# A change to a kernel

A Trainium2 kernel in raw Bass. Each change is traced through the code before it is run; then its result is given, and at the end why.

## The inputs

From the reference program:

~~~python
kernel_name = 'mk_conv_preact_d2_conv_nhwc256_9af07e'
~~~

The reference program's inputs, by name, type and shape:

~~~text
x: float32 [16, 112, 112, 256]
L0_conv_kernel: float32 [3, 3, 256, 1]
L1_conv_ca_w1: float32 [16, 256]
L1_conv_ca_w2: float32 [256, 16]
L1_conv_lsa_w: float32 [7, 7, 2, 1]
L1_conv_A: float32 [1, 16]
L1_conv_d_w: float32 [1, 1]
L1_conv_d_b: float32 [1]
L1_conv_B_w: float32 [16, 1]
L1_conv_B_b: float32 [16]
L1_conv_C_w: float32 [16, 1]
L1_conv_C_b: float32 [16]
L1_conv_bn_gamma: float32 [256]
L1_conv_bn_beta: float32 [256]
~~~

## The kernel

This version passes the check below. Parts that the changes do not touch are left out, as marked.

~~~python
import concourse.bass as bass
from concourse import mybir
from contextlib import ExitStack
def binary_conv_then_gated_ssm_block(
    nc: bass.Bass,
    x_d: bass.AP,
    conv_k_d: bass.AP,
    w1_d: bass.AP,
    w2_d: bass.AP,
    lsa_d: bass.AP,
    A_d: bass.AP,
    d_w_d: bass.AP,
# ... lines 13 to 20 left out
):
# ... lines 22 to 29 left out
    P = 128
    NB, H, W, C = x_d.shape
    HW = H * W
    NJ = C // P
    GS = C // 32
    RS = 16
    NS = H // RS
    SP = RS * W
    NT = SP // P
    TG = NT // 2
    TP = TG * P
    RT = TP // W
    HB = RT // 2 * W
    NTILE = NS * NJ * 2
# ... lines 44 to 49 left out
    assert XL * 2 ** 16 == PACK * (SPREAD - 1)
    ROUND = 1.5 * 2 ** 23 * PACK
    KS, PAD = 7, 3
    NST = A_d.shape[1]
    NRED = w1_d.shape[2]
    GI = min(P // NST, NB)
    NGRP = NB // GI
# ... lines 57 to 59 left out
    assert HW % TC == 0 and YW % W == 0
    NQB = -(-NT // 4)
    EPS = 1e-5
    assert HB * 2 == TP and NT % 2 == 0 and NB % GI == 0
    x1_d = nc.dram_tensor("x1_scratch", (NB, P, 2 * NS, NJ, TP), fp32, kind="Internal").ap()
    feat_d = nc.dram_tensor("feat_scratch", (2, NB, HW), fp32, kind="Internal").ap()
    ssm_d = nc.dram_tensor("ssm_scratch", (NGRP, 3, GI, HW), fp32, kind="Internal").ap()
# ... lines 67 to 70 left out
    with ctx:
        def sb(name, shape, dt=fp32):
            return ctx.enter_context(nc.sbuf_tensor(name, shape, dt))
# ... lines 74 to 77 left out
        xt = sb("xt", [P, 2 * NS, NJ, TP])
        last_unit = sb("last_unit", [P, NJ, 2, TP])
# ... lines 80 to 82 left out
        xm = [stage[:, 3 * SP + b * TP:3 * SP + (b + 1) * TP] for b in range(2)]
# ... lines 84 to 95 left out
        SQ = TP // 4
        srow = [hsum[:, SP // 2 + b * 2 * SQ:SP // 2 + (b + 1) * 2 * SQ].rearrange("p (a n) -> p a n", a=2)
                for b in range(2)]
        scratch = sb("scratch", [P, 4 * TP], fp16)
        packed = [scratch[:, 2 * b * TP:2 * (b + 1) * TP].bitcast(i32) for b in range(2)]
# ... lines 101 to 104 left out
        ident = sb("ident", [P, P])
        groups = sb("groups", [P, P])
        over_c = sb("over_c", [P, 32])
        NCNT = 16
        assert NS + 9 <= NCNT
        counts = sb("counts", [P, NJ, NCNT])
        pair_counts = sb("pair_counts", [P, NJ, 2, NCNT])
        weighted = sb("weighted", [P, NJ, 2, NCNT])
        coef = sb("coef", [P, NJ, 2, NCNT])
# ... lines 114 to 117 left out
        w1 = sb("w1", [P, NJ, NRED])
        w2 = sb("w2", [NRED, C])
        xsum_p = sb("xsum_p", [P, NJ, 2 * NS])
        xsum_2 = sb("xsum_2", [P, 2, NJ])
        mean_low = sb("mean_low", [P, NJ])
        x1max_p = sb("x1max_p", [P, NJ, 2 * NS])
        x1sq_p = sb("x1sq_p", [P, NJ, NS])
        xsum = sb("xsum", [P, 2, NJ])
        mean0 = sb("mean0", [P, 2, NJ])
        st = sb("st", [P, 16, NJ])
        fc_in = sb("fc_in", [P, NJ, 2])
        hid2 = sb("hid2", [NRED, 2])
        hid = sb("hid", [NRED, 1])
# ... lines 131 to 137 stand in the diff
        psum = pb("psum", [P, 8 * 512])
        bank = [psum[:, b * 1024:(b + 1) * 1024] for b in range(4)]
        turn = bank[0:2]
        tile_ps = bank[2]
        max_ps = [bank[3][:, 0:512], bank[3][:, 512:1024]]
        grp_ps = tile_ps[:, 1008:1008 + NJ]
        x_strips = x_d.rearrange("b h w c -> b (h w) c")
        out_strips = out_d.rearrange("b h w c -> b (h w) c")
        NU = H2 // RT
        assert NU == NS and NTILE == 4 * NU and NU >= 4
        def unit_px(u, part):
            p0 = part * H2 * W + u * TP
            return p0, p0 + TP
# ... lines 151 to 171 left out
        states = sb("states", [P, GI])
# ... lines 173 to 186 left out
        evacuated = sem("evacuated")
# ... lines 188 to 210 left out
        hid_in = sem("hid_in")
# ... lines 212 to 218 left out
        maxed = sem("maxed")
        sum_out = [sem(f"sum_out{b}") for b in range(2)]
        max_turned = sem("max_turned")
        reduced = sem("reduced")
        summed = sem("summed")
        averaged = sem("averaged")
        rows_turned = sem("rows_turned")
        rows_made = sem("rows_made")
# ... lines 227 to 241 left out
        def tile(n):
            u = (n // 4 - 1) % NU
            return (u, n % 2, n // 2 % 2) if n >= NTILE - 4 else (u, n // 2 % 2, n % 2)
        def pair_of(n):
            u, part, _ = tile(n)
            return (2 * u + part + 2) % NP
        def place_of(g):
            if g < NP:
                return g % 5, g // 5 + 1
            b = (g - NP) % 3
            return b, (NP + 4 - b) // 5 + (g - NP) // 3 + 1
        def place_before(g):
            if g < NP:
                return g - 5
            return g - 3 if g >= NP + 3 else NP - 1 - (NP - 1 - (g - NP)) % 5
        def pair_turned(g):
            i, k = divmod(g, NP)
# ... lines 259 to 265 stand in the diff
            return i < NB - 2 and 2 <= c < 10
        def halves_done(i, c):
            return 8 * i + c - 1
        first_ring = (tile_ps, turn[0], turn[1])
        def turns(b, ring, n):
            return (n + ring - 1 - b) // ring
        KP = P // GI
        NQ = HW // KP
        R = GI * NST
        KR = 2 * GI
        RQ = 32
        KW = RQ + KR
        ND, NROW = 3, 2
        ND1, NROW1 = 4, 4
        WQ = W + KS - 1
        GW = GI * W
        BW = SP // 4
        BR = BW // W
        assert BR * W == BW
# ... lines 285 to 293 left out
        assert NF + 2 * FP <= 3 * SP
        low_fp = NF + FP + FP // 2
        assert low_fp + NQ <= NF + 2 * FP and 4 * NQ <= 4 * TP and 5 * NQ <= 4 * SP
        px = [[spare[:, k * NQ:(k + 1) * NQ] for k in range(4)] + [stage[:, low_fp:low_fp + NQ]],
              [xcf[0][:, k * NQ:(k + 1) * NQ] for k in range(4)] + [xcf[1][:, 0:NQ]]]
        assert NGRP == 2 and 4 * NQ <= 2 * SP
# ... lines 300 to 304 left out
        assert 2 * (WS + KW + 32 + R) <= NJ * HP * WP
# ... lines 306 to 309 left out
        assert NROW * TC + 2 * YW <= 4 * TP
        s_out = [hsum[0:H, k * GW:(k + 1) * GW] for k in range(2)]
        s_map = hsum[0:H, 0:GW]
        assert 2 * GW <= SP
# ... lines 314 to 316 left out
        assert NROW * TC + 2 * YW + 3 * GW // 2 <= 4 * TP
# ... lines 318 to 324 left out
        def store_last(eng, part, q):
            r0, r1 = part_rows(part)
            for a in range(BR):
                eng.dma_start(gate_d[0, r0 // BR:r1 // BR, q, a * W:(a + 1) * W],
                              split[1][r0 + a:r1:BR, q, (GI - 1) * W:GI * W]).then_inc(last_out[min(q, 1)], 16)
        def store_gates(eng, k, i0, i1):
            eng.wait_ge(split_made, 2 * k + 1)
            p0 = (k * GI + i0 + 1) % NB
# ... lines 333 to 337 left out
        def load_y(eng, k, q, part=None):
            r0, r1 = (0, H) if part is None else part_rows(part)
            done = k * NCG + r1 // (TC // W)
            for b in range(2):
                eng.wait_ge(y_out[b], 16 * turns(b, 2, done))
# ... lines 343 to 345 left out
            for a in range(ya):
                eng.dma_start(y_in[q][r0 + a:r1:ya, :].rearrange("h (b w) -> h b w", w=W),
                              y_d[k, r0 // ya:r1 // ya, q * GI:(q + 1) * GI, a * W:(a + 1) * W]
# ... lines 349 to 381 left out
        assert GI == 2 * IB
# ... lines 383 to 394 left out
        def small_ps(i):
            return tile_ps if i < NB - 1 else turn[1]
        def store_px(sp, g, k, t):
            sp.dma_start(ssm_d[g, k, :, :].rearrange("i (k n) -> (i k) n", k=KP), t).then_inc(ssm_out[g], 16)
        def load_m(sp, g, t):
            sp.dma_start(t, feat_d[0, g * GI:(g + 1) * GI, :].rearrange("b (k n) -> (b k) n", k=KP)).then_inc(feat_in, 16)
        def load_features(sp, g):
            for k in range(2):
                sp.dma_start(fpad[k][:, g * GI:(g + 1) * GI, PAD:PAD + W],
                             feat_d[k, g * GI:(g + 1) * GI, :].rearrange("b (h w) -> h b w", w=W)).then_inc(conv_in, 16)
# ... lines 405 to 423 left out
        def load_spread(sp, n):
# ... lines 425 to 429 left out
            sp.dma_start(place[:, 0:w],
                         ssm_d[g, 2, :, c0:c0 + w].rearrange("i (o t) -> o i t", o=1).broadcast_to(
                             [NST, GI, w])).then_inc(done, 16)
# ... lines 433 to 488 left out
        def evac_y(act, n):
# ... lines 490 to 492 left out
            nc.scalar.activation(yrow[n % 2], y_ps(n), ACT.Identity).then_inc(y_evac, 1)
        def spread(pe, n):
# ... lines 495 to 501 left out
            for q, (q0, q1) in enumerate(halves_of(w)):
                r0 = q * RQ
                last = nc.tensor.matmul(dx_ps(n)[0:R, q0:q1], sel_dx[r0:r0 + KR, :],
                                        place[r0:r0 + KR, 0:q1 - q0], start=True, stop=True)
            last.then_inc(dx_made, 1)
        def read_out(pe, n):
# ... lines 508 to 510 left out
            for q in range(4):
                last = nc.tensor.matmul(y_ps(n)[32 * q:32 * (q + 1), :], w_y,
                                        hs[n % 2][:, q * YW:(q + 1) * YW], start=True, stop=True)
            last.then_inc(y_made, 1)
        def convolve(g, b, k):
            dw, f = divmod(k, 2)
            i0 = g * GI + b * IB
# ... lines 518 to 521 left out
        with nc.Block() as block:
            @block.sync
            def _(sp):
                def load_x(g):
# ... lines 526 to 533 left out
                    sp.dma_start(xin[b], x_strips[i, p0:p1, :].rearrange("(p t) c -> p t c", t=TG)
                                 ).then_inc(x_in[b], 16)
                def load_g(i, c):
                    for j in range(NJ):
                        sp.wait_ge(stored[c % NU][j], (i + 1) * 16)
                    if i == 0 and c == 0:
                        sp.wait_ge(bands_out, 16)
                    if i * NP + c >= 4:
                        sp.wait_ge(maxed, i * NP + c - 3)
                        sp.wait_ge(summed, i * NP + c - 3)
                    sp.dma_start(xg[ring(i, c)], x1_d[i, :, c, :, :]
                                 ).then_inc(g_in[ring(i, c)], 16)
                def store(i, u, j):
                    sp.wait_ge(added, i * NTILE + 4 * u + 2 * j + 2)
                    sp.dma_start(x1_d[i, :, u:2 * NU:NU, j, :], unit(i, j, u)).then_inc(stored[u][j], 16)
# ... lines 549 to 555 stand in the diff
                                 ).then_inc(feats_out, 16)
                sp.dma_start(kraw[:], conv_k_d).then_inc(kraw_in, 16)
                for g in range(5):
                    load_x(g)
                for dst, src in ((w1, w1_d), (w2, w2_d), (gammas, gamma_d), (betas, beta_d)):
                    sp.dma_start(dst[:], src).then_inc(params_in, 16)
                sp.dma_start(lsa[:, :], lsa_d.broadcast_to([H, KS * KS * 2])).then_inc(lsa_in, 16)
                for g in range(5, NP + 3):
                    load_x(g)
                sp.wait_ge(band_steps, KS * 2 * KS)
                sp.dma_start(bands_d, bands0.rearrange("p d k h -> p (d k h)")).then_inc(bands_out, 16)
                def first_group(h):
                    if h == 0:
# ... lines 569 to 575 stand in the diff
                    if h == 2:
                        for j in range(NJ):
                            sp.wait_ge(stored[NU - 1][j], 16 * (NB - 1))
                        sp.wait_ge(squared, (NB - 1) * NP)
                        load_m(sp, 0, px[0][0])
                    if h == 11:
                        for k, t, n in ((2, 4, 6), (1, 3, 7), (0, 2, 8)):
                            sp.wait_ge(delta_steps, n)
                            store_px(sp, 0, k, px[0][t])
                def image(i):
                    for h in range(NP):
                        if h >= 2:
                            load_x((i + 1) * NP + h + 1)
# ... lines 589 to 615 left out
                    if n + NROW < NCG:
                        load_rows(sp, n + NROW)
                    if n + ND < NCG:
                        load_spread(sp, n + ND)
                    if n >= 1:
                        store_y(sp, n - 1)
                    if n >= 3 and n % 2:
                        sums_out(NB - 1, (n - 3) // 2)
                store_y(sp, NCG - 1)
                sums_out(NB - 1, NS - 1)
                max_out(NB - 1)
                for u in range(NU):
                    for j in range(NJ):
# ... lines 629 to 635 stand in the diff
                steps(nc.gpsimd.memset(ident[:, :], 0.0))
                steps(nc.gpsimd.affine_select(out=ident[:, :], in_=ident[:, :], compare_op=ALU.not_equal, fill=1.0,
                                              base=0, pattern=[[-1, P]], channel_multiplier=1))
                steps(nc.gpsimd.memset(groups[:, :], 1.0))
                view = groups[:, :].rearrange("p (g c) -> p g c", c=GS)
                steps(nc.gpsimd.affine_select(out=view, in_=view, compare_op=ALU.is_ge, fill=0.0,
                                              base=0, pattern=[[-GS, P // GS], [0, GS]], channel_multiplier=1))
                steps(nc.gpsimd.affine_select(out=view, in_=view, compare_op=ALU.is_ge, fill=0.0,
                                              base=GS - 1, pattern=[[GS, P // GS], [0, GS]], channel_multiplier=-1))
                steps(nc.gpsimd.memset(picks, 1.0))
                view = picks.rearrange("p (b c) -> p b c", c=P)
                steps(nc.gpsimd.affine_select(out=view, in_=view, compare_op=ALU.is_ge, fill=0.0,
                                              base=0, pattern=[[-3, 4], [0, P]], channel_multiplier=1))
# ... lines 649 to 660 left out
                for src, col in ((A_d[0, :], 0), (B_w_d[:, 0], 1), (B_b_d, 2), (C_w_d[:, 0], 3), (C_b_d, 4)):
                    for i in range(GI):
                        pool.dma_start(scol[i:P:GI, col:col + 1],
# ... lines 664 to 667 left out
                pool.wait_ge(turned, NB * NTILE)
                nc.gpsimd.memset(fpad[0], 0.0).then_inc(pads_made, 1)
                nc.gpsimd.memset(fpad[1][:, 0:GI, :], 0.0).then_inc(pads_made, 1)
                pool.wait_ge(ssm_out[0], 48)
                pool.wait_ge(delta_steps, 8)
                nc.gpsimd.memset(fpad[1][:, GI:NB, :], 0.0).then_inc(pads_made, 1)
            @block.scalar
            def _(act):
                nc.scalar.preload_act_table_set("natural_log_exp_and_others")
                for b in range(2):
                    act.sem_inc(sum_out[b], 1)
                def evacuate(i, n):
# ... lines 680 to 684 left out
                    act.wait_ge(turned, i * NTILE + n + 1)
                    dst = unit_part(i, j, u, part).rearrange("c (p t) -> c p t", t=TG)
                    src = (turned_ps(n) if i else first_ring[n % 3])[:, 0:TP].rearrange("c (t p) -> c p t", t=TG)
                    nc.scalar.activation(dst, src, ACT.Identity, scale=XL if part else 1.0,
                                         accum_out=xsum_p[:, j, 2 * u + part:2 * u + part + 1]).then_inc(evacuated, 1)
                def pack(i, k, first):
                    u, j = divmod(k, NJ)
                    act.wait_ge(convolved, i * (NU * NJ) + k + 1)
                    if not (first and k < 2):
                        act.wait_ge(added, i * NTILE + 2 * k - 2)
                    nc.scalar.activation(packed[k % 2].rearrange("p (b n) -> p b n", b=2),
                                         banks(turn[k % 2], HB), ACT.Identity, bias=border[:, j:j + 1], scale=SPREAD
                                         ).then_inc(conv_packed, 1)
                def square(i, u, j, first):
                    act.wait_ge(added, i * NTILE + 4 * u + 2 * j + 2)
                    if not (first and u == 0 and j == 0):
# ... lines 701 to 704 left out
                def inverse_deviation(i):
# ... lines 706 to 709 left out
                    nc.scalar.activation(par_of(i)[:, 0:NJ], small_ps(i)[:, 1000:1000 + NJ], ACT.Identity,
                                         scale=-1.0 / GS).then_inc(shift_made, 1)
                def hidden(i):
                    act.wait_ge(hid_made, i + 1)
                    nc.scalar.activation(hid2[:, :], small_ps(i)[0:NRED, 960:962], ACT.Relu, accum_out=hid[:, 0:1]).then_inc(hid_in, 1)
                def gate_exp(i):
                    act.wait_ge(gexp_in, i + 1)
                    nc.scalar.activation(st[:, 12, :], st[:, 11, :], ACT.Exp).then_inc(gexp_made, 1)
                def apply_gate(i, c, resident=False):
# ... lines 719 to 721 left out
                    if resident:
                        act.wait_ge(maxed, i * NP + c - 3)
                        act.wait_ge(summed, i * NP + c - 3)
                    else:
                        act.wait_ge(g_in[b], 16 * ring_turns(i, c))
                    src = xt[:, c, 0, :] if resident else xg[b][:, 0, :]
                    ins = nc.scalar.activation(xg[b][:, 0, :], src, ACT.Identity, bias=gbias[:, i % 2, 0:1],
                                               scale=gate_scale(i, 0))
                    if not halved(i, c):
                        src = xt[:, c, 1, :] if resident else xg[b][:, 1, :]
                        ins = nc.scalar.activation(xg[b][:, 1, :], src, ACT.Identity,
                                                   bias=gbias[:, i % 2, 1:2], scale=gate_scale(i, 1))
                    ins.then_inc(gated, 1)
# ... lines 735 to 746 stand in the diff
                evacuate(1, 0)
                def image(i):
                    first, more, channels = i == 0, i + 1 < NB, i >= 1
# ... lines 750 to 760 stand in the diff
                            evacuate(i + 1, NTILE - 2)
                            evacuate(i + 1, NTILE - 1)
                        if h == 1 and channels:
                            hidden(i - 1)
                        if (at := strip_at(i, h, 5)) and h >= 1:
# ... lines 766 to 772 stand in the diff
                        if h == NP - 2 and more:
                            evacuate(i + 1, NTILE - 4)
                        if last:
                            if i + 2 < NB:
                                evacuate(i + 2, 0)
                            square(i, NU - 1, 1, first)
                            if more and channels:
# ... lines 780 to 787 stand in the diff
                            delta_log(act, 0)
                    inverse_deviation(i)
                for i in range(NB):
                    image(i)
                hidden(NB - 1)
                apply_gate(NB - 2, 11)
                average(NB - 2, 9)
                gate_exp(NB - 1)
                apply_gate(NB - 2, 12)
                average(NB - 2, 10)
                apply_gate(NB - 2, 13)
                average(NB - 2, 11)
                act.wait_ge(sel_turned, 1)
                nc.scalar.activation(sel_dx, sel_ps[0:KW, 0:R], ACT.Identity).then_inc(sel_made, 1)
                apply_gate(NB - 1, 0, True)
                act.wait_ge(s_made, 2)
                for b in range(2):
                    ins = nc.scalar.activation(s_map[:, b * IB * W:(b + 1) * IB * W], s_ps[b], ACT.Identity)
                ins.then_inc(s_raw, 1)
                average(NB - 2, 12)
                act.wait_ge(p2_params, 16 * (5 * GI + 2))
# ... lines 809 to 821 left out
            def _(dve):
# ... lines 823 to 829 left out
                for j in range(NJ):
                    for t in range(9):
                        steps(nc.vector.tensor_scalar(taps[:, j, t, :], ident[:, :], kval[:, j, t:t + 1], None, ALU.mult))
# ... lines 833 to 846 left out
                k0 = coef[:, :, 0, NCNT - 1]
# ... lines 848 to 870 left out
                def sums_of_x(i):
                    dve.wait_ge(evacuated, i * NTILE + NTILE)
# ... lines 873 to 911 left out
                def count_step(i, k):
# ... lines 913 to 918 left out
                    if k == 0:
                        ins = nc.vector.tensor_scalar(low, counts[:, :, :], 1.0 / PACK, -TP / 2 / PACK, ALU.mult, ALU.add)
# ... lines 921 to 925 left out
                    elif k == 3:
                        ins = nc.vector.tensor_tensor(weighted[:, :, :, :], pair_counts[:, :, :, :], coef[:, :, :, :],
                                                      ALU.mult)
                    else:
                        ins = nc.vector.tensor_reduce(convsum[:, :], weighted[:, :, :, :].rearrange("p j a k -> p j (a k)"),
# ... lines 931 to 943 left out
                def image_sums(i):
                    steps = Steps(dve, st_steps, i * ST_STEPS)
                    dve.wait_ge(added, i * NTILE + NTILE)
# ... lines 947 to 949 left out
                    assert steps.n == ST0
                def image_squares(i):
# ... lines 952 to 955 left out
                    assert steps.n == ST1
                def image_variance(i):
# ... lines 958 to 965 left out
                    assert steps.n == ST2
                def attention_inputs(i):
# ... lines 968 to 980 left out
                    assert steps.n == ST3
                def gate_argument(i):
                    steps = Steps(dve, st_steps, i * ST_STEPS + ST0 + ST1 + ST2 + ST3)
                    dve.wait_ge(gate_made, i + 1)
                    steps(nc.vector.tensor_scalar(st[:, 11, :], small_ps(i)[:, 980:980 + NJ], -1.0, 80.0, ALU.mult, ALU.min))
                    dve.sem_inc(gexp_in, 1)
                    assert steps.n == ST5
                def image_gate(i):
# ... lines 989 to 996 left out
                    assert steps.n == ST6
                def gate_half(i, c):
                    b = ring(i, c)
                    if c == 2:
                        dve.wait_ge(st_steps, (i + 1) * ST_STEPS)
                    dve.wait_ge(g_in[b], 16 * ring_turns(i, c))
                    nc.vector.tensor_scalar(xg[b][:, 1, :], xg[b][:, 1, :], gate_scale(i, 1), gbias[:, i % 2, 1:2], ALU.mult, ALU.add
                                            ).then_inc(gated_1, 1)
                def max_halves(i, c):
                    dve.wait_ge(gated, i * NP + c + 1)
                    if halved(i, c):
                        dve.wait_ge(gated_1, halves_done(i, c))
                    if c >= 2:
                        dve.wait_ge(max_turned, i * NRED_STEPS + 2 * (c - 1))
                    b = ring(i, c)
# ... lines 1012 to 1024 stand in the diff
                sums_of_x(0)
                mean_of_x(0)
                for h in range(4):
                    make_signs(0, h % 2, h // 2)
                def image(i):
# ... lines 1030 to 1039 stand in the diff
                            reduce_blocks(*at)
                        if h < 2:
                            far_row(i, j)
                            make_signs(i, u + 2, j)
                        add_convolution(i, u, j)
                        if h == 9:
                            edge_counts(i)
                        if h == 10:
                            count_step(i, 0)
                        if h == 11:
                            count_step(i, 1)
                            count_step(i, 2)
                        if h == 12:
                            count_step(i, 3)
                        if h == 2 and channels:
                            image_gate(i - 1)
                        if i == NB - 1 and h in (4, 5, 7, 8, 9, 10):
                            if h == 4:
                                dve.wait_ge(p2_params, 16 * (5 * GI + 2))
# ... lines 1059 to 1062 left out
                    if more:
# ... lines 1064 to 1070 left out
                    if more:
                        make_signs(i + 1, 0, 1)
                    image_variance(i)
                    if more:
# ... lines 1075 to 1081 left out
                nc.vector.tensor_reduce(states[:, :], ident[:, :].rearrange("p (s i) -> p i s", i=GI), AX, ALU.add
                                        ).then_inc(weights_made, 1)
                nc.vector.memset(w_y[:, 2 * GI:32], 0.0).then_inc(weights_made, 1)
                nc.vector.memset(w_dx, 0.0).then_inc(weights_made, 1)
                dve.wait_ge(weights_made, 3)
                for ins in (
                        *(nc.vector.tensor_scalar(w_dx[:, q * RQ + k * GI:q * RQ + (k + 1) * GI], states[:, :],
                                                  scol[:, 1 + k:2 + k], None, ALU.mult)
                          for q in range(2) for k in range(2)),
                        nc.vector.tensor_scalar(w_y[:, 0:GI], states[:, :], scol[:, 3:4], None, ALU.mult),
                        nc.vector.tensor_scalar(w_y[:, GI:2 * GI], states[:, :], scol[:, 4:5], None, ALU.mult)):
# ... lines 1093 to 1095 left out
                gate_argument(NB - 1)
# ... lines 1097 to 1102 left out
                assert NCG == NP
# ... lines 1104 to 1109 left out
            def _(pe):
                pe.wait_ge(consts_made, 2)
                def turn_tile(i, n):
                    u, part, j = tile(n)
                    g = i * NP + pair_of(n)
                    b, times = place_of(g)
                    if j == 0:
                        pe.wait_ge(x_in[b], 16 * times)
                    if i == 0:
                        if n >= 3:
                            pe.wait_ge(evacuated, n - 2)
                    elif n == NTILE - 2:
                        pe.wait_ge(conv_packed, i * NP - 1)
                    elif n == 0:
                        pe.wait_ge(mean_steps, 2 * i)
                    else:
# ... lines 1126 to 1133 stand in the diff
                                                  xin[b][:, t, j * P:(j + 1) * P], ident[:, :])
                    ins.then_inc(turned, 1)
                def group_sums(i):
                    pe.wait_ge(xsum_made, i + 1)
                    nc.tensor.matmul(grp_ps, groups[:, :], xsum[:, i % 2, :], start=True, stop=True).then_inc(grp_made, 1)
                def stat_sums(i):
                    pe.wait_ge(sums_made, i + 1)
                    if i + 2 < NB:
                        pe.wait_ge(evacuated, (i + 2) * NTILE + 1)
                    nc.tensor.matmul(small_ps(i)[:, 1000:1000 + 2 * NJ], groups[:, :], st[:, 0:2, :].rearrange("p a j -> p (a j)"),
                                     start=True, stop=True).then_inc(st_made, 1)
                def hidden(i):
                    pe.wait_ge(fc_in_made, i + 1)
# ... lines 1147 to 1149 left out
                def gate(i):
                    pe.wait_ge(hid_in, i + 1)
                    for j in range(NJ):
                        ins = nc.tensor.matmul(small_ps(i)[:, 980 + j:981 + j], w2[:, j * P:(j + 1) * P], hid[:, :],
                                               start=True, stop=True)
                    ins.then_inc(gate_made, 1)
                def channel_sums(i, c):
                    pe.wait_ge(gated, i * NP + c + 1)
                    if halved(i, c):
                        pe.wait_ge(gated_1, halves_done(i, c))
                    for j in range(NJ):
                        for q in range(4):
                            ins = nc.tensor.matmul(sum_ps(c)[32 * q:32 * (q + 1), :], over_c[:, :],
                                                   xg[ring(i, c)][:, j, q * SQ:(q + 1) * SQ],
                                                   start=j == 0, stop=j == NJ - 1)
                    ins.then_inc(summed, 1)
# ... lines 1166 to 1172 stand in the diff
                        for t in range(4 * q, min(4 * q + 4, TG)):
                            ins = nc.tensor.transpose(max_ps[q][:, (t - 4 * q) * P:(t - 4 * q + 1) * P],
                                                      xm[c % 2][:, t * P:(t + 1) * P],
                                                      ident[:, :])
                        ins.then_inc(max_turned, 1)
                for n in range(NTILE):
                    turn_tile(0, n)
                pe.wait_ge(consts_made, 14)
                group_sums(0)
# ... lines 1182 to 1188 stand in the diff
                    if h == 6:
                        pe.wait_ge(gexp_in, NB - 1)
                        pe.wait_ge(bands_in, 16)
                        pe.wait_ge(conv_in, 32)
                    spatial_products((h - 6) * 3 // 2, (h - 5) * 3 // 2)
                def spatial_products(m0, m1):
                    for m in range(m0, m1):
                        b, k = m % 2, m // 2
                        last = convolve(0, b, k)
                        if k == 2 * KS - 1:
                            last.then_inc(s_made, 1)
                def channels_late(i, c):
                    pe.wait_ge(averaged, i * NP + c - 1)
                    channel_sums(i, c)
                    blocks_back(i, c)
                def image(i):
                    first, more, channels = i == 0, i + 1 < NB, i >= 1
                    last = NP - 1
                    if more and not first:
                        turn_tile(i + 1, 0)
                    for h in range(NP):
                        u, j = divmod(h, NJ)
                        pe.wait_ge(signs_made, i * NP + sign_at(u if u == 0 else min(u + 1, NU - 1), j) + 1)
                        if not (first and h < 2):
                            pe.wait_ge(conv_packed, i * NP + h - 1)
                        if strip_at(i, h, 6):
                            pe.wait_ge(averaged, (i - 1) * NP + h - 5)
                        def tap(b, t):
                            dh, dw = divmod(t, 3)
                            r = u * RT + b * (RT // 2) + dh
                            return nc.tensor.matmul(turn[h % 2][:, b * 512:b * 512 + HB], taps[:, j, t, :],
                                                    signs[:, j, r:r + RT // 2, dw:dw + W], start=t == 0, stop=t == 8)
                        if u == 0:
                            for t in range(9):
                                tap(0, t)
# ... lines 1224 to 1230 stand in the diff
                                if t == 4 and h == 0 and channels:
                                    stat_sums(i - 1)
# ... lines 1233 to 1243 stand in the diff
                                tap(0, t)
                                ins = tap(1, t)
# ... lines 1246 to 1252 stand in the diff
                        at = strip_at(i, h, 5)
                        if h == last and more:
                            if at:
                                blocks_back(*at)
                            turn_tile(i + 1, NTILE - 2)
                            turn_tile(i + 1, NTILE - 1)
                        if at:
                            if h == last and more:
                                pe.wait_ge(evacuated, (i + 2) * NTILE - 1)
                                channel_sums(*at)
                            else:
                                if h >= 1:
# ... lines 1265 to 1272 stand in the diff
                        group_sums(i + 1)
                        if channels:
                            pe.wait_ge(conv_packed, i * NP + NP)
                            channel_sums(i - 1, 9)
                    else:
                            stat_sums(i)
                for i in range(NB):
                    image(i)
                spatial_products(12, 16)
                hidden(NB - 1)
                channels_late(NB - 2, 9)
                gate(NB - 1)
                spatial_products(16, 19)
# ... lines 1286 to 1289 left out
                nc.tensor.transpose(sel_ps[0:KW, 0:R], w_dx, ident[:, :]).then_inc(sel_turned, 1)
# ... lines 1291 to 1306 left out
        assert NB % 2 == 0
# ... lines 1308 to 1317 left out
        def broadcast_gate(dst, s):
            for b in range(4):
                last = nc.tensor.matmul(dst[:, b, :], picked[:, b * P:(b + 1) * P],
                                        gate_rows[:, s * BW:(s + 1) * BW], start=True, stop=True)
            return last
        def halves(t):
            return t.rearrange("p (a n) -> p a n", a=2)
        def quarters(t):
            return halves(t).rearrange("p a (b n) -> p a b n", b=2)
        def slot_quarters(s, j):
            return slots[s][:, :, j, :].rearrange("p a (b n) -> p a b n", b=2)
        def gate_quarters(t):
            return t.rearrange("p (a b) n -> p a b n", a=2)
        curs = sb("curs", [P, 2, 2 * NJ])
# ... lines 1332 to 1338 stand in the diff
        u_made3 = sem("u_made3")
        cur_made3 = sem("cur_made3")
        squared3 = sem("squared3")
        first_u = sem("first_u")
        reduced3 = sem("reduced3")
        bn_steps = sem("bn_steps")
        bn_var = sem("bn_var")
        bn_ln = sem("bn_ln")
        bn_exp = sem("bn_exp")
        gate_ps3 = [banks(psum[:, b * 2048:(b + 1) * 2048], BW) for b in range(2)]
        U3, Q3 = 3, 4
        with nc.Block() as block:
            @block.sync
            def _(sp):
# ... lines 1353 to 1387 left out
                def step(it, more):
                    for n in range(NN):
                        if n < NS or more:
# ... lines 1391 to 1399 left out
            def _(pool):
                load_y(pool, 0, 1)
                load_y(pool, 1, 1, 0)
                store_gates(pool, 0, 0, GI)
# ... lines 1404 to 1410 left out
                store_gates(pool, 1, 0, GI - 1)
# ... lines 1412 to 1452 left out
            def _(dve):
# ... lines 1454 to 1456 left out
                def join_y(n, k, r0, r1):
# ... lines 1458 to 1461 left out
                    steps(nc.vector.tensor_tensor(y0, y0, fpad[0][r0:r1, k * GI:(k + 1) * GI, PAD:PAD + W], ALU.mult))
# ... lines 1463 to 1523 left out
                steps(nc.vector.tensor_tensor(wsum[:, :, 0:NJ], bnsum[:, :, 0:NJ], scales, ALU.mult))
                steps(nc.vector.tensor_tensor(wsum[:, :, NJ:2 * NJ], bnsum[:, :, NJ:2 * NJ], scales, ALU.mult))
                steps(nc.vector.tensor_tensor(wsum[:, :, NJ:2 * NJ], wsum[:, :, NJ:2 * NJ], scales, ALU.mult))
                steps(nc.vector.tensor_reduce(bn[:, 0:2, :].rearrange("p a j -> p (a j)"),
                                              wsum[:, :, :].rearrange("p b k -> p k b"), AX, ALU.add))
# ... lines 1529 to 1547 left out
            def _(pe):
                def spatial_products(m0, m1):
                    for m in range(m0, m1):
                        b, k = m % 2, m // 2
                        last = convolve(1, b, k)
                        if k == 2 * KS - 1:
                            last.then_inc(s_made, 1)
# ... lines 1555 to 1583 left out
        E4, W4, X4, T4 = 3, 1, 2, 2 * TG
# ... lines 1585 to 1587 left out
        assert 2 * (x2_at + NJ * SP) <= NJ * HP * WP
# ... lines 1589 to 1592 left out
        with nc.Block() as block:
            @block.sync
            def _(sp):
                for s in range(NS):
                    sp.sem_inc(arrived4[s], 32)
                def step(it, more):
                    for n in range(NN):
                        h, s = divmod(n, NS)
                        if n < NS or more:
                            sp.wait_ge(x2_made, it * (2 * NN) + 2 * (n + 1) + X4)
                            load_slot(sp, arrived4, image_at(it, h + 1), place(it, h + 1), s)
                        sp.wait_ge(staged, it * (NN * TG) + (n + 1) * TG + E4)
# ... lines 1605 to 1614 left out
            def _(pe):
# ... lines 1616 to 1622 left out
                def step(it, more):
                    for n in range(NN):
                        if n + 2 < NN or more:
                            spread(it, n + 2)
                        pe.wait_ge(x2_made, it * (2 * NN) + 2 * (n + 1) + X4)
                        for k in range(TG):
                            if k != 3:
                                pe.wait_ge(staged, it * (NN * TG) + n * TG + (k if k > 3 else k + 1))
                            for v in range(2):
                                for j in range(NJ):
                                    block_in = x2[n % 2][:, j, :].rearrange("c (p t) -> c t p", t=NT)[:, 2 * k + v, :]
                                    last = nc.tensor.transpose(
                                        out_ps[k % 4][:, v * C + j * P:v * C + (j + 1) * P], block_in, ident[:, :])
                            last.then_inc(turned4, 1)
# ... lines 1637 to 1642 left out
            def _(act):
# ... lines 1644 to 1655 left out
                def step(it, more):
                    for n in range(NN):
                        if n + 1 < NN or more:
                            relu(it, n + 1)
                        act.wait_ge(written[n % 2], it * (16 * NS) + 16 * (n // 2) + W4)
                        for k in range(TG):
                            act.wait_ge(turned4, it * (NN * TG) + n * TG + k + 1 + T4)
                            nc.scalar.activation(outs[n % 2][:, 2 * k:2 * k + 2, :].rearrange("p t c -> p (t c)"),
                                                 out_ps[k % 4], ACT.Identity).then_inc(staged, 1)
# ... lines 1665 to 1670 left out
            def _(dve):
# ... lines 1672 to 1688 left out
                def step(it, more):
                    for n in range(NN):
                        first = isinstance(it, int) and it == 0 and n == 0
                        if not first and (n + 1 < NN or more):
                            make_u(it, n + 1)
                        for j in range(NJ):
                            dve.wait_ge(relu_made, it * (2 * NN) + 2 * n + j + 1)
                            if j == 0:
                                dve.wait_ge(turned4, it * (NN * TG) + (n - 1) * TG + T4)
                            nc.vector.tensor_tensor(halves(x2[n % 2][:, j, :]), halves(xc[n % 2][:, j, :]),
                                                    slots[n % NS][:, :, j, :], ALU.add).then_inc(x2_made, 1)
                        if first:
# ... lines 1701 to 1737 left out
~~~

## The check

Each version is built for the chip and then run in the instruction-level simulator with its race detector on. The run must end, and the outputs must be finite and agree with the reference within bounds. A version can fail by a data race, a semaphore race, a deadlock, NaN or inf, wrong values, a read of memory that it has not written, or a refusal by the build. The simulator fills memory that was never written with NaN and refuses most reads of bytes that still belong to an earlier tile. The race detector takes semaphore waits and drains, with what follows from them, as order. Queue order serves between TensorE's matmuls and transposes, except in the row-tile case below; on another engine it does not order a compute instruction's write after an earlier compute instruction's read, whatever the distance. It also counts as data races, when nothing orders them, two engines on one PSUM bank and 32-partition quadrant, reads included; two matmuls from different row tiles of one tiling mode into one bank and quadrant; and two Pool instructions in which different Q7 cores both read or both write the same 16 partitions, the cores being counted from each operand's start partition. A wait on an engine's compute instruction covers its earlier compute instructions. Most reads of SBUF or PSUM bytes last written under another tensor's name are refused, padding included.

## Change 1, to the kernel above

~~~diff
--- before.py
+++ after.py
@@ -131,7 +131,7 @@
         gbias = sb("gbias", [P, 2, NJ])
         par = sb("par", [P, NB, 2 * NJ])
         bnsum = sb("bnsum", [P, NB, 2 * NJ])
-        pmax = sb("pmax", [P, 2 * NS * TG])
+        pmax = sb("pmax", [P, 2, 2 * NS * TG])
         pmax_rows = sb("pmax_rows", [2 * NS * TG, P])
         gammas = sb("gammas", [P, NJ])
         betas = sb("betas", [P, NJ])
@@ -259,7 +259,10 @@
             return i * NTILE + (2 * k + 2 if k < NP - 2 else k + NP + 1)
         def pair(k):
             return (k - 2) % NP
-        rows_ps = max_ps[1][0:2 * NS * TG, 384:384 + P]
+        def rows_ps(i):
+            if i < NB - 3:
+                return tile_ps[0:2 * NS * TG, TP:TP + P]
+            return max_ps[1][0:2 * NS * TG, 384:384 + P]
         def turned_ps(n):
             return turn[0] if n == NTILE - 2 else tile_ps
         def halved(i, c):
@@ -549,7 +552,7 @@
                 def sums_out(i, s):
                     sp.wait_ge(averaged, i * NP + 2 * s + 2)
                     sp.dma_start(feat_d[0, i, s * SP:(s + 1) * SP].rearrange("(a q n) -> q a n", a=2, q=4),
-                                 srow[s % 2][0:P:32, :, :]).then_inc(sum_out[s % 2], 16)
+                                 srow[(i * NS + s) % 2][0:P:32, :, :]).then_inc(sum_out[(i * NS + s) % 2], 16)
                 def max_out(i):
                     sp.wait_ge(rows_made, i + 1)
                     sp.dma_start(feat_d[1, i, :].rearrange("(b p) -> b p", p=P), pmax_rows[:, :]
@@ -569,7 +572,7 @@
                         sp.wait_ge(turned, NB * NTILE)
                         sp.wait_ge(feats_out, 16 * GI + 1)
                         for b in range(2):
-                            sp.wait_ge(sum_out[b], 16 * GI * turns(b, 2, NS) + 1)
+                            sp.wait_ge(sum_out[b], 16 * turns(b, 2, GI * NS) + 1)
                         sp.dma_start(bands_flat, bands_d).then_inc(bands_in, 16)
                         sp.wait_ge(pads_made, 2)
                         load_features(sp, 0)
@@ -629,7 +632,7 @@
                         sp.wait_ge(stored[u][j], 16 * NB)
                 sp.wait_ge(feats_out, 16 * NB + 1)
                 for b in range(2):
-                    sp.wait_ge(sum_out[b], NB * 16 * turns(b, 2, NS) + 1)
+                    sp.wait_ge(sum_out[b], 16 * turns(b, 2, NB * NS) + 1)
             @block.gpsimd
             def _(pool):
                 steps = Steps(pool, consts_made, 0)
@@ -735,12 +738,13 @@
                 def max_rows(i):
                     act.wait_ge(rows_turned, i + 1)
                     act.wait_ge(feats_out, i * 16 + 1)
-                    nc.scalar.activation(pmax_rows[:, :], rows_ps, ACT.Identity).then_inc(rows_made, 1)
+                    nc.scalar.activation(pmax_rows[:, :], rows_ps(i), ACT.Identity).then_inc(rows_made, 1)
                 def average(i, c):
-                    s, b = c // 2, c // 2 % 2
+                    g = i * NS + c // 2
+                    b = g % 2
                     act.wait_ge(summed, i * NP + c + 1)
                     if c % 2 == 0:
-                        act.wait_ge(sum_out[b], i * (16 * turns(b, 2, NS)) + 16 * (s // 2) + 1)
+                        act.wait_ge(sum_out[b], 16 * (g // 2) + 1)
                     nc.scalar.activation(srow[b][:, c % 2, :], sum_ps(c), ACT.Identity).then_inc(averaged, 1)
                 for n in range(NTILE):
                     evacuate(0, n)
@@ -750,11 +754,13 @@
                     for h in range(NP):
                         u, j = divmod(h, NJ)
                         last = h == NP - 1
+                        if h == 2 and channels:
+                            gate_exp(i - 1)
                         if 2 <= h < NP - 1 and more:
                             evacuate(i + 1, 2 * h - 2)
                         if last and more:
                             evacuate(i + 1, NTILE - 3)
-                        if h == 5 and i >= 2:
+                        if i >= 2 and h == (6 if more else 5):
                             max_rows(i - 2)
                         pack(i, h, first)
                         if last and more:
@@ -766,7 +772,7 @@
                             average(*at)
                         if h >= 2 and not last and more:
                             evacuate(i + 1, 2 * h - 1)
-                        if h == 0 and more:
+                        if h == (1 if channels else 0) and more:
                             evacuate(i + 1, 1)
                         if h >= 1:
                             square(i, (h - 1) // NJ, (h - 1) % NJ, first)
@@ -780,8 +786,6 @@
                                 average(i - 1, 9)
                         if at := strip_at(i, h, 3):
                             apply_gate(*at)
-                        if h == 1 and channels:
-                            gate_exp(i - 1)
                         if i == NB - 1 and h == 6:
                             delta_exp(act, 0)
                         if i == NB - 1 and h == 8:
@@ -1012,13 +1016,12 @@
                     nc.vector.tensor_tensor(xm[c % 2], xg[b][:, 0, :], xg[b][:, 1, :], ALU.max
                                             ).then_inc(maxed, 1)
                 def reduce_blocks(i, c):
-                    if c == 0:
-                        if i >= 1:
-                            dve.wait_ge(rows_turned, i)
+                    if c == 0 and i >= 2:
+                        dve.wait_ge(rows_turned, i - 1)
                     for q in range(2):
                         t0, t1 = 4 * q, min(4 * q + 4, TG)
                         dve.wait_ge(max_turned, i * NRED_STEPS + 2 * c + q + 1)
-                        nc.vector.tensor_reduce(pmax[:, c * TG + t0:c * TG + t1],
+                        nc.vector.tensor_reduce(pmax[:, i % 2, c * TG + t0:c * TG + t1],
                                                 max_ps[q][:, 0:(t1 - t0) * P].rearrange("p (t c) -> p t c", c=P),
                                                 AX, ALU.max).then_inc(reduced, 1)
                 dve.wait_ge(consts_made, 14)
@@ -1030,10 +1033,10 @@
                     more, channels = i + 1 < NB, i >= 1
                     for h in range(NP):
                         u, j = divmod(h, NJ)
-                        if h == 1 and channels:
-                            gate_argument(i - 1)
                         if h >= 2 and u + 2 < NU:
                             make_signs(i, u + 2, j)
+                        if h == 2 and channels:
+                            gate_argument(i - 1)
                         if at := strip_at(i, h, 4):
                             max_halves(*at)
                         if at := strip_at(i, h, 5):
@@ -1126,8 +1129,11 @@
                         pe.wait_ge(evacuated, i * NTILE + (n if n < NTILE - 1 else NTILE - 2))
                         if n == 1 and i >= 2:
                             pe.wait_ge(shift_made, i - 1)
+                            pe.wait_ge(hid_in, i - 1)
                         if n == 2 and i >= 2:
                             pe.wait_ge(gexp_in, i - 1)
+                        if n == 11 and i >= 3:
+                            pe.wait_ge(rows_made, i - 2)
                     ring = turned_ps(n) if i else first_ring[n % 3]
                     for t in range(TG):
                         ins = nc.tensor.transpose(ring[:, t * P:(t + 1) * P],
@@ -1166,7 +1172,7 @@
                 def blocks_back(i, c):
                     pe.wait_ge(maxed, i * NP + c + 1)
                     for q in range(2):
-                        if c == 0 and i >= 1 and q == 1:
+                        if c == 0 and i >= NB - 2 and q == 1:
                             pe.wait_ge(rows_made, i)
                         if c >= 1:
                             pe.wait_ge(reduced, i * NRED_STEPS + 2 * c + q - 1)
@@ -1182,7 +1188,7 @@
                 pe.wait_ge(taps_made, 4 + 9 * NJ)
                 def max_rows(i):
                     pe.wait_ge(reduced, i * NRED_STEPS + NRED_STEPS)
-                    nc.tensor.transpose(rows_ps, pmax[:, :], ident[:, :]).then_inc(rows_turned, 1)
+                    nc.tensor.transpose(rows_ps(i), pmax[:, i % 2, :], ident[:, :]).then_inc(rows_turned, 1)
                 def spatial(h):
                     if h < 6:
                         return
@@ -1224,7 +1230,7 @@
                                 if t < 3:
                                     nc.tensor.matmul(turn[h % 2][:, 0:W], taps[:, j, t, :], above[:, t:t + W],
                                                      start=False, stop=False)
-                                if t == 5 and more and (h == 1 or first):
+                                if t == 5 and more and first:
                                     turn_tile(i + 1, h)
                             pe.wait_ge(signs_made, i * NP + sign_at(1, j) + 1)
                             for t in range(9):
@@ -1233,11 +1239,16 @@
                                 ins = tap(1, t)
                         else:
                             for t in range(9):
-                                if t == 5 and h == 5 and i >= 2 and more:
+                                if t == 5 and h == 6 and i >= 2 and more:
+                                    pe.wait_ge(evacuated, (i + 1) * NTILE + 2 * h - 2)
                                     max_rows(i - 2)
                                 if t == 5 and not more:
                                     spatial(h)
-                                if t == (3 if h == last else 5) and more:
+                                if t == 3 and h == 2 and channels:
+                                    if more:
+                                        pe.wait_ge(evacuated, (i + 1) * NTILE + 2)
+                                    gate(i - 1)
+                                if t == (3 if h == last else 7 if h == 2 else 5) and more:
                                     turn_tile(i + 1, 2 * h - 2)
                                 if t == 8 and h == last and more:
                                     turn_tile(i + 1, NTILE - 3)
@@ -1246,7 +1257,7 @@
                         ins.then_inc(convolved, 1)
                         if h == 1 and channels:
                             if more:
-                                pe.wait_ge(evacuated, (i + 1) * NTILE + 2)
+                                pe.wait_ge(evacuated, (i + 1) * NTILE + 1)
                             hidden(i - 1)
                         if h == 5 and not more:
                             max_rows(i - 2)
@@ -1265,8 +1276,8 @@
                                     pe.wait_ge(conv_packed, i * NP + h)
                                     channel_sums(*at)
                                 blocks_back(*at)
-                        if h == 1 and channels:
-                            gate(i - 1)
+                        if h == 1 and channels and more:
+                            turn_tile(i + 1, 1)
                         if 2 <= h < last and more:
                             turn_tile(i + 1, 2 * h - 1)
                     if more:
@@ -1332,7 +1343,8 @@
         G0 = (3 * GW + 1) // 2
         g1_p = scratch[:, :].bitcast(fp32)[:, G0:G0 + NB * NS * NJ].rearrange("p (n j o) -> p n j o", n=2 * NS, j=NJ)
         g2_p = scratch[:, :].bitcast(fp32)[:, G0 + NB * NS * NJ:G0 + 2 * NB * NS * NJ].rearrange("p (n j o) -> p n j o", n=2 * NS, j=NJ)
-        wsum = sb("wsum", [P, NB, 2 * NJ])
+        assert 2 * NJ * NCNT == NB * 2 * NJ
+        wsum = weighted[:, :, :, :].rearrange("p j a k -> p (j a k)").rearrange("p (b k) -> p b k", k=2 * NJ)
         bn = sb("bn", [P, 12, NJ])
         arrived3 = [sem(f"arrived3_{s}") for s in range(NS)]
         spread3 = sem("spread3")
~~~

### Trace

**Step 1. Hunks in order.**
- `pmax` gets a parity axis.
- `rows_ps` becomes a function: `tile_ps[0:98, TP:TP+P]` for `i < NB-3`, otherwise the old place in `max_ps[1]`.
- `srow`/`sum_out` in `sums_out` go by `i*NS+s`; two waits take new totals.
- ACT: `max_rows`, `average`; `gate_exp` to the top of h=2; `max_rows(i-2)` to h=6; `evacuate(i+1,1)` to h=1.
- DVE: `reduce_blocks` waits for an older `rows_turned`; `gate_argument` moves to h=2.
- PE: `turn_tile` gains `hid_in` and `rows_made` waits; `blocks_back` waits on `rows_made` only for `i >= NB-2`; `max_rows` uses the parity and moves from h=5 to h=6; `gate` and tile 1 move.
- `wsum` becomes a view of `weighted`.

**Step 2. Sizes.** From x's shape, [16, 112, 112, 256], NS=7, NP=14, W=112, SP=1792, TG=7, TP=896, NTILE=28. The new assert, 2·2·16=64=NB·4, needs NB=16; GI=8 and NGRP=2 agree. `pmax` grows by 98·4=392 bytes and `wsum` frees 256, net 136. The full total cannot be formed.

**Step 3. `sum_out` counts.** Does the odd NS break the parity? With g=i·7+s, g=0 and g=1 wait for 1, g=2 for 17, g=7 (i=1, s=0, b=1) for 16·3+1=49, after g=1,3,5. The last, g=111, waits for 16·55+1. Totals: `turns(b,2,56)`=28 each, `turns(b,2,112)`=56 each. `averaged` orders each store behind its rows. Each DMA is complete before its slot's next average, so no increments mix. This closes.

**Step 4. Small results in `tile_ps`, image i with 2 ≤ i ≤ 14.** `tile_ps` covers two banks; columns 896:1024 lie in the second, with 960, 980, 1000 and 1008. PE h=1: `hidden(i-1)` waits for `evacuated` (i+1)·28+1, tile 0, then tile 1 waits for `hid_in` ≥ i, the ACT read. h=2, t=3: `gate(i-1)` waits for +2, tile 1. Tile 2 at t=7 waits for `gexp_in` ≥ i, after DVE's read. Each PE write of the bank follows the reader before it.

**Step 5. Does the new order deadlock?** ACT h=1: pack, `hidden`, average, evacuate 1; PE supplies `hidden`, `channel_sums`, tile 1 in that order. ACT h=2 begins with `gate_exp`, needing DVE's `gate_argument`, needing PE's `gate` at t=3; that needs tile 1 evacuated, already done at ACT h=1. Pack 2 is not needed by any of these. For i=0 the `first` path keeps tiles 0 and 1 as before. No cycle shows in the printed lines.

**Step 6. Rows in `tile_ps`, h=6.** PE waits for `evacuated` +10 (tile 9, ACT h=5), transposes rows, then tile 10. ACT evacuates 10, then reads the rows. Tile 11 has `n == 11 and i >= 3`: `rows_made` ≥ (i+1)-2 = i-1, exactly `max_rows(i-2)`. No PE write meets that read. For i-2=13, `rows_ps` returns `max_ps[1]`; the last image keeps `max_rows` at h=5.

**Step 7. `pmax` parity.** `reduce_blocks(i',0)` needs the rows of i'-2 transposed: count i'-1, as the new wait says. Closed.

**Step 8. What else did `max_rows` at h=5 guard?** It begins with `pe.wait_ge(reduced, i * NRED_STEPS + NRED_STEPS)`. Who else relied on that? `blocks_back` writes `max_ps[q]`; for c ≥ 1 it waits for `reduced ... + 2*c + q - 1`. For c=0 it has only the `maxed` wait and, formerly from i=1 on and now only for `i >= NB-2`, `rows_made` for q=1. The `reduced` wait in `max_rows(i-2)` at h=5, t=5, used to stand before `blocks_back(i-1,0)` at the end of h=5.

The body of `strip_at` is left out, but its mapping follows from uses: `average(i-1,9)` and `channel_sums(i-1,9)` at the image's end, skipped at the next h=0, and the wait `(i-1)*NP+h-5` beside lag 6. So lag 5 gives (i-2, h+9) below h=5 and (i-1, h-5) from there.

Take i=2. DVE h=4: `max_halves(*at)` with lag 4 is (1,0) and raises `maxed` to 15. After it comes `reduce_blocks(0,13)`, reading `max_ps[0]` and `max_ps[1]`. PE h=4 made those blocks. PE h=5: `blocks_back(1,0)` waits for `maxed` ≥ 1·14+0+1=15, which was raised before those two reads. Then it transposes into `max_ps[0]`, and for q=1 into `max_ps[1]`, without `rows_made` because 1 < 14.

**Step 9. Could another wait order them?** Besides the `x_in` wait of tile 8, PE h=5 waits for:
- `signs_made` for unit 3, j=1: made at DVE h=3.
- `conv_packed` 28+4, later 28+5: pack (2,4) waits for `added` 56+6, DVE h=2.
- `averaged` 14: `average(0,13)`, needing only `summed` and the store.
- tile 8: `evacuated` through tile 7, ACT h=4. Some lines of `evacuate` are left out, but that tile's destination is unit 0, whose adds belong to h=0 and 1.
- `gated` 15: `apply_gate(1,0)`, ACT h=3.

None of these, `x_in` included, covers DVE's `reduce_blocks(0,13)`. `max_turned` runs from PE to DVE only. The `max_rows(0)` wait on `reduced` 28 now comes at h=6, too late. So PE's writes and DVE's reads touch the same bytes and bank unordered. The Trainium skill's page on PSUM says two engines on one bank and quadrant are not arbitrated and must be guarded by semaphore. The same gap recurs for images 3 to 14.

**Step 10. `wsum`.** The multiplies on `weighted[...]` write all 64 columns before `tensor_reduce` reads; the name stays `weighted`. The earlier use ends in the first block. Fine.

**Step 11. Weighing.** Counts, parity, the `tile_ps` sharing and the wait order hold in the printed lines. The uncovered pair is `transpose(max_ps[q]...)` of `blocks_back(1,0)` against the reads in `reduce_blocks(0,13)`; the race detector should report it in image 2. If timing makes them overlap, wrong maxima could also follow, but the race is met first. Forecast: a data race on `max_ps`.

Verdict before the run: it fails with a data race (chance of passing: 5 in 100).

### Result

The version failed with a data race.

~~~text
PsumBankConflict: PSUM bank conflict (core 0): PE WRITE(psum) and the earlier DVE READ(psum) both use PSUM bank 6, partitions 0-31, and nothing orders them: the earlier instruction is DVE instruction #480 and engine PE is only synchronized with DVE instructions through #479.
Prior Instruction I-7735 : DVE TensorReduce wait:S[max_turned]>=27 out=[dt.float32@pmax_set+91:[[196, 128], [1, 4]]] in=[dt.float32@psum_set+3072:[[4096, 128], [128, 4], [1, 128]]] op=AluOpType.max axis=AxisListType.X  update:S[reduced]++1
Current Instruction I-13600 :  PE Matmult wait:S[maxed]>=15 out=[dt.float32@psum_set+3072:[[4096, 128], [1, 128]]] in=[dt.float32@ident_set:[[128, 128], [1, 128]], dt.float32@stage_set+5376:[[7168, 128], [1, 128]]] start_tensor_calc=True stop_tensor_calc=True is_transpose=True tile_size=(128, 128) tile_position=(0, 0) 
~~~

## Trying a fix

Steps 8 and 9 found it: the DVE read with `max_turned` >= 27 is `reduce_blocks(0, 13)`, q=0; the PE write with `maxed` >= 15 is `blocks_back(1, 0)`. At c=0 the existing `reduced` formula gives exactly the missing counts, so its guard must admit c=0 for later images.

~~~diff
--- before.py
+++ after.py
@@ -1175,5 +1175,5 @@
                         if c == 0 and i >= NB - 2 and q == 1:
                             pe.wait_ge(rows_made, i)
-                        if c >= 1:
+                        if i >= 1 or c >= 1:
                             pe.wait_ge(reduced, i * NRED_STEPS + 2 * c + q - 1)
                         for t in range(4 * q, min(4 * q + 4, TG)):
~~~

For image 1 the halves now wait for `reduced` 27 and 28, each covering the last DVE read of its bank. The DVE makes these reductions at h=4 and PE supplied their blocks before, so no cycle shows; the old `max_rows` place waited for as much, earlier. For images 14 and 15 `rows_made` already implies the count. The remaining risk is a second fault in left-out lines. Chance of passing: 86 in 100.

The patched version passed the check.

The run confirms that the widened guard closes the reported pair and that nothing else in the check fails; the patched version was not run on a chip. The patch cures the fault: a wait on the reads' own completion. It gives up only the overlap of those reads with the next image's first transposes. The try's reason for images 14 and 15 holds only for q=1, the one half that waits for `rows_made`. For q=0 of image 14 the count is already covered by `max_rows(13)`, which waits for `reduced` at h=5 of the last image before `blocks_back(14, 0)`; for q=0 of image 15 the earlier order would stand in left-out lines, so the wait cannot be called redundant there from the print. That the DVE reduces at h=4 rests on the left-out `strip_at`.

## Why change 1 failed

The checker's PSUM bank rule and the message decide the case: a PE write and a DVE read of one bank and quadrant need a wait between them. In the passing kernel, `max_rows(0)` at h=5, t=5 gave that order.

The Trainium skill's PSUM page says the chip does not arbitrate a shared bank: overlap raises `PSUM_COLLISION` and gives wrong reads. On hardware the maxima can therefore come out wrong if the accesses overlap in time; that was not run.

The trace in hindsight. The forecast was right, and by the real cause. Steps 8 and 9 decided it. One detail of step 9 is worded loosely: `average(0,13)` has an odd c and itself waits only for `summed`; the store enters through the `sum_out` wait of `average(0,12)`, which ACT runs before it. This does not change the verdict.

Step 8 inferred the lag of `strip_at` from its uses, since its body is left out; the pair of waits in the message fits it. Step 9 rested partly on left-out lines of `evacuate`; the message settles that no other wait covered this read. The later images that step 9 names were not reported. The patched version keeps the `tile_ps` sharing, `sum_out` counts, `pmax` parity and `wsum` view, and it passed the check with them.

To carry over. When a PE instruction with a wait is moved later, list the buffers that later PE writes reuse, and recount whether the first write of a new image (the c=0 case) still waits for the previous image's last reads.
